# A change to a kernel

A Trainium2 kernel in raw Bass. Each change is traced through the code before it is run; then its result is given, and at the end why.

## The inputs

The reference program's inputs, by name, type and shape:

~~~text
L0_attn_x: float32 [8, 256, 128]
L0_attn_Wqa: float32 [128, 64]
L0_attn_Wqb: float32 [64, 128]
L0_attn_Wkva: float32 [128, 32]
L0_attn_Wkvb: float32 [32, 64]
L0_attn_Wout: float32 [128, 128]
L0_attn_bout: float32 [128]
L0_ffn_wqkv: float32 [2, 128, 1536]
L0_ffn_q_scale: float32 [2, 64]
L0_ffn_k_scale: float32 [2, 64]
L0_ffn_wo: float32 [2, 512, 128]
L0_ffn_ln_g: float32 [2, 128]
L0_ffn_ln_b: float32 [2, 128]
L0_ffn_w1: float32 [2, 128, 682]
L0_ffn_b1: float32 [2, 682]
L0_ffn_w2: float32 [2, 341, 128]
L0_ffn_b2: float32 [2, 128]
~~~

## The kernel

This version passes the check below. Parts that the changes do not touch are left out, as marked.

~~~python
import numpy as np
import concourse.bass as bass
from concourse import mybir
from contextlib import ExitStack
FP32 = mybir.dt.float32
BF16 = mybir.dt.bfloat16
ALU = mybir.AluOpType
ACT = mybir.ActivationFunctionType
AX = mybir.AxisListType
PARTS = 128
BATCH, SEQ, DIM = 8, 256, 128
TILES = SEQ // PARTS
A_HEADS, A_KV = 16, 4
A_D = DIM // A_HEADS
A_GROUP = A_HEADS // A_KV
A_QL, A_KVL = 64, 32
A_QK = A_HEADS + A_KV
A_SCALE = A_D ** -0.5
SPLIT = 3
A_STACK = SPLIT * SPLIT * A_D
DEPTH, HEADS, HD = 2, 8, 64
WINDOW = 64
INNER = HEADS * HD
PAIRS = HEADS // 2
QK_SCALE = 8.0
HID = int(DIM * 4 * 2 / 3)
HCH = [(c, min(PARTS, HID - c)) for c in range(0, HID, PARTS)]
NCH = len(HCH)
GROUPS = BATCH // 2
GT = 2 * TILES
EPS = 1e-5
TINY = 1e-24
NEG = -1e30
C_ID = 0
C_MA = C_ID + PARTS
# ... lines 36 to 38 left out
C_RA = C_MB1 + B1K
C_RB = C_RA + 2 * TILES * A_D
C_END = C_RB + 2 * TILES * 2 * HD
def shape_constants():
# ... lines 43 to 65 left out
    for n, (lo, hi) in enumerate(((cos, cos), (-sin, sin))):
        tab = np.concatenate([lo, hi], 1)
        both = np.stack([tab * np.tile(scale, 2), tab / np.tile(scale, 2)], 1).astype(f)
# ... lines 69 to 71 left out
ONE = 1
class Own:
    def __init__(self, eng, sem, per):
        self.eng, self.sem, self.per, self.n, self.base = eng, sem, per, 0, 0
    def begin(self, index):
        self.base, self.n = index * self.per, 0
    def end(self):
        assert self.n == self.per, (self.sem.name, self.n, self.per)
    def step(self, ins):
        self.n += 1
        ins.then_inc(self.sem, 1)
        self.eng.wait_ge(self.sem, self.base + self.n)
def build_program(nc, a, out):
    ctx = ExitStack()
    with ctx:
        def sb(name, shape, dt=FP32):
            return ctx.enter_context(nc.sbuf_tensor(name, shape, dt))
        def pb(name, shape, dt=FP32):
            return ctx.enter_context(nc.psum_tensor(name, shape, dt))
        def sem(name):
            return ctx.enter_context(nc.semaphore(name))
# ... lines 93 to 111 left out
        A_W = DIM + 2 * A_KV * A_D
# ... lines 113 to 184 left out
        bank = [pb(f"bank{i}", [PARTS, 1024]) for i in range(4)]
# ... lines 186 to 189 left out
        def S(name):
            if name not in names:
                names[name] = sem(name)
            return names[name]
        block = ctx.enter_context(nc.Block())
        def plain(eng):
            eng.sem_inc(S("plain"), 1)
        def full(i):
            return bank[i // 2][:, (i % 2) * 512:(i % 2) * 512 + 512]
        sc_a = [bank[0], bank[1]]
        USES_A = [(0, 0, 8), (1, 0, 4), (1, 4, 4), (0, 8, 8), (1, 8, 4), (1, 12, 4)]
        NUA = len(USES_A)
# ... lines 202 to 204 left out
        def keys_a(qt):
            return (qt + 1) * PARTS
        def p_slice_a(qt, h):
            return p_a[:, h, 0:PARTS] if qt == 0 else p_a[:, h, PARTS:PARTS + SEQ]
        USES_B = [(0, (0, 2, 4, 6)), (0, (1, 3, 5, 7)), (1, (0, 2)), (1, (1, 3)), (1, (4, 6)), (1, (5, 7))]
        NUB = len(USES_B)
# ... lines 211 to 214 left out
        def keys_b(qt):
            return PARTS if qt == 0 else B1K
        def p_slice_b(par, qt, h):
            return p_b0[par][:, h, :] if qt == 0 else p_b1[par][:, h, WINDOW:SEQ]
        def done(x, per, first):
            return per * x if first else per * (x - 1)
        lnf = [full(0), full(1)]
        up = [[full(2), full(3)], [full(4), full(5)]]
# ... lines 223 to 261 left out
        FFN_LOADS = 1 + 3 * NCH + 3
        @block.tensor
        def _(t):
            for name in ("a_xnT a_qkv a_st a_sc a_pT a_pv a_oT a_y a_h0T b_qk b_vp b_trT b_sc b_pT b_pv b_y f_h f_ty f_up "
                         "f_down").split():
                t.sem_inc(S(name), ONE)
# ... lines 268 to 274 left out
            t.wait_ge(S("consts_cast"), 1)
            def a_norm_t(b, first=False):
                t.wait_ge(S("a_xn"), ONE + b + 1)
                if not first:
                    t.wait_ge(S("a_h0T_out"), ONE + b - 1)
                for n in range(TILES):
                    m = t.transpose(misc_a[:, n * PARTS:(n + 1) * PARTS], xn[:, n, :], ident)
                m.then_inc(S("a_xnT"), 1)
            def a_proj(b):
                t.wait_ge(S("a_xnT_out"), ONE + b + 1)
                for n in range(TILES):
                    m = t.matmul(misc_a[:, n * A_W:(n + 1) * A_W], xnT[:, n * PARTS:(n + 1) * PARTS], w_a[:, :],
                                 start=True, stop=True)
                m.then_inc(S("a_qkv"), 1)
# ... lines 289 to 356 left out
                if more:
                    t.wait_ge(S("a_rope"), ONE + b + 2)
                else:
                    t.wait_ge(S("a_h0T_out"), ONE + b)
                for n in range(TILES):
                    m = t.transpose(misc_a[:, n * PARTS:(n + 1) * PARTS], o_a[:, n, :], ident)
                m.then_inc(S("a_oT"), 1)
                t.wait_ge(S("a_oT_out"), ONE + b + 1)
                for n in range(TILES):
                    m = t.matmul(misc_a[:, n * DIM:(n + 1) * DIM], oT_a[:, n * PARTS:(n + 1) * PARTS], wout[:, :],
                                 start=True, stop=True)
                m.then_inc(S("a_y"), 1)
            def a_h0(b):
                t.wait_ge(S("a_h0"), ONE + b + 1)
                for n in range(TILES):
                    m = t.transpose(misc_a[:, n * PARTS:(n + 1) * PARTS], z_a[:, n, :], ident)
                m.then_inc(S("a_h0T"), 1)
            def a_body(b, more):
                a_scores(b, 0)
                a_scores(b, 1)
                if more:
                    a_norm_t(b + 1)
                a_scores(b, 2)
                a_scores(b, 3)
                if more:
                    a_proj(b + 1)
                for h in range(4):
                    a_turn_p(b, h)
                    if h >= 1:
                        a_values(b, h - 1)
                a_scores(b, 4)
                for h in range(4, 8):
                    a_turn_p(b, h)
                    a_values(b, h - 1)
                a_scores(b, 5)
                for h in range(8, A_HEADS):
                    a_turn_p(b, h)
                    a_values(b, h - 1)
                a_values(b, A_HEADS - 1)
                if more:
                    a_stack_t(b + 1)
                a_out(b, more)
                a_h0(b)
            t.wait_ge(S("w_ready"), 2)
            a_norm_t(0, first=True)
            a_proj(0)
            a_stack_t(0)
            with t.Fori(0, BATCH - 1) as b:
                a_body(b, True)
            a_body(BATCH - 1, False)
            def b_proj(i, n):
                if n == 0:
                    t.wait_ge(S("b_hT"), ONE + 2 * i + 2)
                    t.wait_ge(S("b_trT_out"), ONE + 4 * i)
                else:
                    t.wait_ge(S("b_rot"), ONE + 2 * i + 1)
                for c in range(2):
                    m = t.matmul(pj[:, c * INNER:(c + 1) * INNER], hT[:, n * PARTS:(n + 1) * PARTS],
                                 wqkv[:, c * INNER:(c + 1) * INNER], start=True, stop=True)
                m.then_inc(S("b_qk"), 1)
            def b_v(i):
                t.wait_ge(S("b_rot"), ONE + 2 * i + 2)
                for n in range(TILES):
                    m = t.matmul(pj[:, n * INNER:(n + 1) * INNER], hT[:, n * PARTS:(n + 1) * PARTS],
                                 wqkv[:, 2 * INNER:3 * INNER], start=True, stop=True)
                    m.then_inc(S("b_vp"), 1)
            def b_turn_qk(i, n):
                t.wait_ge(S("b_qkr"), ONE + 2 * i + n + 1)
                for c in range(2):
                    if n == 0:
                        t.wait_ge(S("b_v"), ONE + 2 * i + c + 1)
                    else:
                        t.wait_ge(S("b_trT_out"), ONE + 4 * i + c + 1)
                    for p in range(PAIRS):
                        m = t.transpose(pj[:, c * 512 + p * PARTS:c * 512 + (p + 1) * PARTS],
                                        rc[:, n, c, p * PARTS:(p + 1) * PARTS], ident)
                    m.then_inc(S("b_trT"), 1)
            def b_scores(x, par, u):
                qt, heads = USES_B[u]
                nk = keys_b(qt)
                if u == 0:
                    t.wait_ge(S("b_trT_out"), ONE + 4 * x + 4)
                t.wait_ge(S("b_exp"), ONE + x * NUB + (u - 2 if u >= 2 else 0))
                dst = sc_b[u % 3]
                mask = mask_b0[:, :, :] if qt == 0 else mask_b1[:, :, :]
                k0, k1 = (0, PARTS) if qt == 0 else (WINDOW, SEQ)
                t.matmul(dst[:, 0:len(heads) * nk], ident_h[:, :], mask.rearrange("p a b -> p (a b)"),
                         start=True, stop=False, skip_group_check=True)
                for n, h in enumerate(heads):
                    r = (h % 2) * HD
                    m = t.matmul(dst[:, n * nk:(n + 1) * nk],
                                 qkT[par][r:r + HD, 0, h // 2, qt * PARTS:(qt + 1) * PARTS],
                                 qkT[par][r:r + HD, 1, h // 2, k0:k1], start=False, stop=True,
                                 skip_group_check=True)
                m.then_inc(S("b_sc"), 1)
            def b_turn_p(i, par, h):
                t.wait_ge(S("b_p"), ONE + i * HEADS + h + 1)
                t.wait_ge(S("b_pT_act" if h % 2 == 0 else "b_pT_dve"), ONE + i * (HEADS // 2) + h // 2)
                dst = pt_b[h % 2]
                t.transpose(dst[:, 0:PARTS], p_b0[par][:, h, :], ident)
                for kb in range(2):
                    m = t.transpose(dst[:, (kb + 1) * PARTS:(kb + 2) * PARTS],
                                    p_b1[par][:, h, kb * PARTS:(kb + 1) * PARTS], ident)
                m.then_inc(S("b_pT"), 1)
            def b_values(i, par, p):
                t.wait_ge(S("b_pT_act"), ONE + i * (HEADS // 2) + p + 1)
                t.wait_ge(S("b_pT_dve"), ONE + i * (HEADS // 2) + p + 1)
                if p == 0:
                    t.wait_ge(S("b_x"), ONE + i)
                if p == 2:
                    t.wait_ge(S("b_o"), ONE + 2 * i + 1)
                for kb in range(2):
                    q0 = kb * PARTS
                    for k in range(2):
                        h = 2 * p + k
                        src = pT_b[:, h % 4, 0:SEQ] if kb == 0 else pT_b[:, h % 4, SEQ:SEQ + PARTS]
                        m = t.matmul(ov_b[k * HD:(k + 1) * HD, (p % 2) * SEQ + q0:(p % 2) * SEQ + SEQ],
                                     v_b[par][:, kb, h * HD:(h + 1) * HD], src, start=(kb == 0), stop=(kb == 1),
                                     skip_group_check=True)
                m.then_inc(S("b_pv"), 1)
            def b_out(i):
                t.wait_ge(S("b_o"), ONE + 2 * i + 2)
                for p in range(PAIRS):
                    m = t.matmul(ov_b[:, 0:SEQ], wo[:, p, :], oT_b[:, p, :], start=(p == 0), stop=(p == PAIRS - 1))
                m.then_inc(S("b_y"), 1)
            def b_step(i, par, one, two):
                nxt = 1 - par
                if one:
                    b_v(i + 1)
                b_turn_p(i, par, 0)
                b_turn_p(i, par, 1)
                if one:
                    b_turn_qk(i + 1, 0)
                b_values(i, par, 0)
                b_turn_p(i, par, 2)
                b_turn_p(i, par, 3)
                if one:
                    b_turn_qk(i + 1, 1)
                b_values(i, par, 1)
                if one:
                    b_scores(i + 1, nxt, 0)
                if two:
                    b_proj(i + 2, 0)
                if one:
                    b_scores(i + 1, nxt, 1)
                b_turn_p(i, par, 4)
                b_turn_p(i, par, 5)
                if one:
                    b_scores(i + 1, nxt, 2)
                b_values(i, par, 2)
                b_turn_p(i, par, 6)
                b_turn_p(i, par, 7)
                if one:
                    b_scores(i + 1, nxt, 3)
                b_values(i, par, 3)
                if two:
                    b_proj(i + 2, 1)
                if one:
                    b_scores(i + 1, nxt, 4)
                b_out(i)
                if one:
                    b_scores(i + 1, nxt, 5)
            def f_norm_t(i):
                t.wait_ge(S("f_hT"), ONE + 4 * i + 4)
                t.wait_ge(S("f_y"), ONE + i)
                for n in range(GT):
                    m = t.transpose(lnf[0][:, n * PARTS:(n + 1) * PARTS], hTf[:, n // TILES, (n % TILES) * PARTS:(n % TILES + 1) * PARTS], ident)
                m.then_inc(S("f_h"), 1)
            def f_back_t(i):
                t.wait_ge(S("f_y"), ONE + i + 1)
                t.wait_ge(S("f_yT"), ONE + i)
                for n in range(GT):
                    m = t.transpose(lnf[1][:, n * PARTS:(n + 1) * PARTS], yf[:, n, :], ident)
                m.then_inc(S("f_ty"), 1)
            def f_up(i, c):
                if c == 0:
                    t.wait_ge(S("f_yT"), ONE + i + 1)
                h0, n = HCH[c]
                use = i * NCH + c
                if c < 2:
                    t.wait_ge(S("f_act"), ONE + i * NCH)
                else:
                    t.wait_ge(S("f_act"), ONE + i * NCH + c - 1)
                for half in range(2):
                    col = (1 - half) * HID + h0
                    m = t.matmul(up[half][c % 2][0:n, :], w1[:, col:col + n], yfT[:, :], start=True, stop=True)
                    m.then_inc(S("f_up"), 1)
            def f_down(i, c):
                h0, n = HCH[c]
                t.wait_ge(S("f_act"), ONE + i * NCH + c + 1)
                if c == 0:
                    t.wait_ge(S("f_x"), ONE + i)
                m = t.matmul(down[:, :], w2[0:n, c, :], act[0:n, c, :], start=(c == 0), stop=(c == NCH - 1))
                if c == NCH - 1:
                    m.then_inc(S("f_down"), 1)
            def f_body(i, more):
                f_up(i, 0)
                f_up(i, 1)
                if more:
                    f_norm_t(i + 1)
                f_up(i, 2)
                f_down(i, 0)
                f_down(i, 1)
                f_down(i, 2)
                if more:
                    f_back_t(i + 1)
            with t.Fori(0, DEPTH) as l:
                i0 = l * BATCH
                t.wait_ge(ld_att, l * 64 + 64)
                t.wait_ge(S("a_h0T_out"), ONE + BATCH)
                t.wait_ge(S("f_x"), ONE + l * GROUPS)
                b_proj(i0, 0)
                b_proj(i0, 1)
                b_v(i0)
                b_turn_qk(i0, 0)
                b_turn_qk(i0, 1)
                b_proj(i0 + 1, 0)
                b_proj(i0 + 1, 1)
                for u in range(NUB):
                    b_scores(i0, 0, u)
                with t.Fori(0, (BATCH - 2) // 2) as j:
                    b_step(i0 + 2 * j, 0, True, True)
# ... lines 579 to 582 left out
                t.wait_ge(ld_ffn, (l + 1) * (16 * FFN_LOADS))
                t.wait_ge(S("b_x"), ONE + i0 + BATCH)
                f_norm_t(g0)
                f_back_t(g0)
# ... lines 587 to 596 left out
        def _(s):
            for name in ("a_xnT_out a_st_out a_exp a_pT_act a_oT_out a_h0T_out b_hT b_sq b_v b_trT_out b_exp b_pT_act b_o "
                         "f_hT f_yT f_gate").split():
                s.sem_inc(S(name), ONE)
# ... lines 601 to 607 left out
            def a_xnT(b):
                s.wait_ge(S("a_xnT"), ONE + b + 1)
                s.wait_ge(S("a_qkv"), ONE + b)
                s.activation(xnT[:, :], misc_a[:, 0:SEQ], ACT.Copy).then_inc(S("a_xnT_out"), 1)
            def a_stack_out(b):
                k = 0
                for n in range(TILES):
                    for h0 in range(0, A_QK, 8):
                        hs = min(8, A_QK - h0)
                        s.wait_ge(S("a_st"), ONE + b * 6 + k + 1)
                        if k == 0:
                            s.wait_ge(S("a_sc"), ONE + b * NUA)
                        src = pt_a[k % 2].bitcast(BF16)[0:A_STACK, 0:hs * PARTS].rearrange("p (h q) -> p h q", h=hs)
                        s.activation(qkT_a[:, h0:h0 + hs, n * PARTS:(n + 1) * PARTS], src, ACT.Copy)\
                            .then_inc(S("a_st_out"), 1)
                        k += 1
            def a_exp(b, u):
                qt, h0, nh = USES_A[u]
                s.wait_ge(S("a_sc"), ONE + b * NUA + u + 1)
                s.wait_ge(S("a_nm"), ONE + b * NUA + u + 1)
                if u == 0:
                    s.wait_ge(S("a_pT"), ONE + b * A_HEADS)
                nk = keys_a(qt)
                for i in range(nh):
                    m = s.activation(p_slice_a(qt, h0 + i), sc_a[u % 2][:, i * nk:(i + 1) * nk], ACT.Exp,
                                     bias=nm_a[:, qt, h0 + i:h0 + i + 1], scale=A_SCALE,
                                     accum_out=sum_a[:, qt, h0 + i:h0 + i + 1])
                m.then_inc(S("a_exp"), 1)
            def a_pT_out(b, h):
                s.wait_ge(S("a_pT"), ONE + b * A_HEADS + h + 1)
                if h >= 4:
                    s.wait_ge(S("a_pv"), ONE + b * A_HEADS + h - 3)
                s.activation(pT_a[:, h % 4, :], pt_a[h % 2][:, 0:PARTS + SEQ], ACT.Copy).then_inc(S("a_pT_act"), 1)
            def a_tail(b):
                s.wait_ge(S("a_oT"), ONE + b + 1)
                s.activation(oT_a[:, :], misc_a[:, 0:SEQ], ACT.Copy).then_inc(S("a_oT_out"), 1)
                s.wait_ge(S("a_h0T"), ONE + b + 1)
                s.activation(xT[:, bass.ds(b, 1), :].rearrange("p o s -> p (o s)"), misc_a[:, 0:SEQ], ACT.Copy)\
                    .then_inc(S("a_h0T_out"), 1)
# ... lines 647 to 660 left out
                    a_pT_out(b, h)
                if more:
                    a_stack_out(b + 1)
                a_tail(b)
            a_xnT(0)
            a_stack_out(0)
            with s.Fori(0, BATCH - 1) as b:
                a_body(b, True)
            a_body(BATCH - 1, False)
            def b_hT(i, b):
                s.wait_ge(S("b_vp"), ONE + 2 * i)
                src = xT[:, bass.ds(b, 1), :].rearrange("p o s -> p (o s)")
                s.activation(hT[0:64, :], src[0:64, :], ACT.Copy).then_inc(S("b_hT"), 1)
                s.activation(hT[64:128, 1:SEQ], src[64:128, 0:SEQ - 1], ACT.Copy).then_inc(S("b_hT"), 1)
            def b_sq(i, n):
                s.wait_ge(S("b_qk"), ONE + 2 * i + n + 1)
                s.wait_ge(S("b_ss"), ONE + 2 * i + n)
                s.activation(sq[:, :, :].rearrange("p c n -> p (c n)"), pj[:, :], ACT.Square).then_inc(S("b_sq"), 1)
            def b_v(x, par, first=False):
                for n in range(TILES):
                    s.wait_ge(S("b_vp"), ONE + 2 * x + n + 1)
                    if n == 0:
                        s.wait_ge(S("b_pv"), ONE + done(x, PAIRS, first))
                    s.activation(v_b[par][:, n, :], pj[:, n * INNER:(n + 1) * INNER], ACT.Copy).then_inc(S("b_v"), 1)
            def b_qkT(x, par, n, first=False):
                for c in range(2):
                    s.wait_ge(S("b_trT"), ONE + 4 * x + 2 * n + c + 1)
                    if n == 0 and c == 0:
                        s.wait_ge(S("b_sc"), ONE + done(x, NUB, first))
                    s.activation(qkT[par][:, c, :, n * PARTS:(n + 1) * PARTS],
                                 pj[:, c * 512:(c + 1) * 512].rearrange("p (a q) -> p a q", a=PAIRS),
                                 ACT.Copy).then_inc(S("b_trT_out"), 1)
            def b_exp(x, par, u, first=False):
                qt, heads = USES_B[u]
                s.wait_ge(S("b_sc"), ONE + x * NUB + u + 1)
                s.wait_ge(S("b_nm"), ONE + x * NUB + u + 1)
                if u == 0:
                    s.wait_ge(S("b_pT"), ONE + done(x, HEADS, first))
                nk = keys_b(qt)
                for n, h in enumerate(heads):
                    m = s.activation(p_slice_b(par, qt, h), sc_b[u % 3][:, n * nk:(n + 1) * nk], ACT.Exp,
                                     bias=nm_b[par][:, qt, h:h + 1], scale=r_q8[par][:, qt, h:h + 1],
                                     accum_out=sum_b[par][:, qt, h:h + 1])
                m.then_inc(S("b_exp"), 1)
            def b_pT_out(i, h):
                s.wait_ge(S("b_pT"), ONE + i * HEADS + h + 1)
                if h >= 4:
                    s.wait_ge(S("b_pv"), ONE + i * PAIRS + h // 2 - 1)
                s.activation(pT_b[:, h % 4, :], pt_b[h % 2][:, 0:PARTS + SEQ], ACT.Copy).then_inc(S("b_pT_act"), 1)
            def b_o(i, k):
                s.wait_ge(S("b_pv"), ONE + i * PAIRS + 2 * k + 2)
                s.wait_ge(S("b_y"), ONE + i)
                s.activation(oT_b[:, 2 * k:2 * k + 2, :], ov_b[:, :].rearrange("p (a q) -> p a q", a=2), ACT.Copy)\
                    .then_inc(S("b_o"), 1)
            def b_step(i, b, par, one, two):
                nxt = 1 - par
                if one:
                    b_v(i + 1, nxt)
                b_pT_out(i, 0)
                if one:
                    b_qkT(i + 1, nxt, 0)
                b_pT_out(i, 2)
                if one:
                    b_qkT(i + 1, nxt, 1)
                if two:
                    b_hT(i + 2, b + 2)
                if one:
                    b_exp(i + 1, nxt, 0)
                if two:
                    b_sq(i + 2, 0)
                b_pT_out(i, 4)
                b_o(i, 0)
                if one:
                    b_exp(i + 1, nxt, 1)
                b_pT_out(i, 6)
                if one:
                    b_exp(i + 1, nxt, 2)
                    b_exp(i + 1, nxt, 3)
                b_o(i, 1)
                if two:
                    b_sq(i + 2, 1)
                if one:
                    b_exp(i + 1, nxt, 4)
                    b_exp(i + 1, nxt, 5)
            def f_hT(i, g):
                s.wait_ge(S("f_h"), ONE + i)
                src = xT[:, bass.ds(g * 2, 2), :]
                for n in range(2):
                    s.activation(hTf[0:64, n, :], src[0:64, n, :], ACT.Copy).then_inc(S("f_hT"), 1)
                    s.activation(hTf[64:128, n, 1:SEQ], src[64:128, n, 0:SEQ - 1], ACT.Copy).then_inc(S("f_hT"), 1)
            def f_yT(i):
                s.wait_ge(S("f_ty"), ONE + i + 1)
                s.wait_ge(S("f_up"), ONE + i * (2 * NCH))
                s.activation(yfT[:, :], lnf[1], ACT.Identity, bias=ln_b[:, 0:1], scale=ln_g[:, 0:1])\
                    .then_inc(S("f_yT"), 1)
            def f_gate(i, c):
                h0, n = HCH[c]
                s.wait_ge(S("f_up"), ONE + i * (2 * NCH) + 2 * c + 1)
                s.wait_ge(S("f_act"), ONE + i * NCH)
                s.activation(gate[0:n, c, :], up[0][c % 2][0:n, :], ACT.Gelu, bias=b1[0:n, 1, c:c + 1])\
                    .then_inc(S("f_gate"), 1)
            def f_body(i, g, more):
                if more:
                    f_hT(i + 1, g + 1)
                for c in range(NCH):
                    f_gate(i, c)
                if more:
                    f_yT(i + 1)
            with s.Fori(0, DEPTH) as l:
                i0 = l * BATCH
                s.wait_ge(S("b_zero"), 2)
                s.wait_ge(S("f_x"), ONE + l * GROUPS)
                s.wait_ge(S("a_h0T_out"), ONE + BATCH)
                b_hT(i0, 0)
                b_sq(i0, 0)
                b_sq(i0, 1)
                b_v(i0, 0, first=True)
                b_qkT(i0, 0, 0, first=True)
                b_qkT(i0, 0, 1, first=True)
                b_hT(i0 + 1, 1)
                b_sq(i0 + 1, 0)
                b_sq(i0 + 1, 1)
                for u in range(NUB):
                    b_exp(i0, 0, u, first=True)
                with s.Fori(0, (BATCH - 2) // 2) as j:
                    b_step(i0 + 2 * j, 2 * j, 0, True, True)
                    b_step(i0 + 2 * j + 1, 2 * j + 1, 1, True, True)
                b_step(i0 + (BATCH - 2), BATCH - 2, 0, True, False)
                b_step(i0 + (BATCH - 1), BATCH - 1, 1, False, False)
                g0 = l * GROUPS
                s.wait_ge(ld_ffn, (l + 1) * (16 * FFN_LOADS))
                s.wait_ge(S("b_x"), ONE + i0 + BATCH)
                f_hT(g0, 0)
                f_yT(g0)
                with s.Fori(0, GROUPS - 1) as g:
# ... lines 796 to 798 left out
        def _(v):
            for name in ("a_ve a_xn a_rope a_nm a_pT_dve a_o a_ve2 a_h0 b_tab b_ss b_n2 b_rot b_r8 b_scq b_mx b_nm b_inv "
                         "b_p b_pT_dve b_x f_st f_mv f_ve f_y f_act f_x").split():
                v.sem_inc(S(name), ONE)
            v.memset(minus_half[:, :], -0.5).then_inc(S("half"), 1)
# ... lines 804 to 819 left out
            def bcast_heads(x, n, h, d):
                return x.unsqueeze(2).broadcast_to([PARTS, n, h, d])
# ... lines 822 to 834 left out
            def a_norm(b):
                src = x_all[:, bass.ds(b, 1), :, :].rearrange("p o t d -> p (o t) d")
                v.wait_ge(S("a_rs"), ONE + b + 1)
                v.wait_ge(S("a_xnT"), ONE + b)
                for n in range(TILES):
                    m = v.tensor_scalar(xn[:, n, :], src[:, n, :], mv[:, n, 0:1], rs1[:, n:n + 1],
                                        ALU.subtract, ALU.mult)
                m.then_inc(S("a_xn"), 1)
            def a_rope(b):
                v.wait_ge(S("a_qkv"), ONE + b + 1)
                v.wait_ge(S("a_sum"), ONE + b)
                v.wait_ge(S("a_v"), ONE + b)
                qkv = misc_a[:, 0:TILES * A_W].rearrange("p (t w) -> p t w", t=TILES)
                w = A_QK * A_D
                qk = qkv[:, :, 0:w].rearrange("p t (h d) -> p t h d", d=A_D)
                v.tensor_tensor(rope_c[:, :, :, :], qk, bcast_heads(cos_a, TILES, A_QK, A_D), ALU.mult)
                for k in range(2):
                    v.tensor_tensor(rope_s[:, :, :, k::2], qk[:, :, :, 1 - k::2],
                                    bcast_heads(sin_a[:, :, k::2], TILES, A_QK, A_D // 2), ALU.mult)
                v.tensor_copy(v_new[:, :, :], qkv[:, :, w:A_W]).then_inc(S("a_rope"), 1)
            def a_max(b, u):
                qt, h0, nh = USES_A[u]
                v.wait_ge(S("a_sc"), ONE + b * NUA + u + 1)
                if u == 0:
                    v.wait_ge(S("a_exp"), ONE + b * NUA)
                nk = keys_a(qt)
                own_s.step(v.tensor_reduce(mx_a[:, qt, h0:h0 + nh], sc_a[u % 2][:, :].rearrange("p (h k) -> p h k", k=nk),
                                           AX.X, ALU.max))
                v.tensor_scalar(nm_a[:, qt, h0:h0 + nh], mx_a[:, qt, h0:h0 + nh], -A_SCALE, None, ALU.mult)\
                    .then_inc(S("a_nm"), 1)
            def a_pT_out(b, h):
                v.wait_ge(S("a_pT"), ONE + b * A_HEADS + h + 1)
                if h >= 4:
                    v.wait_ge(S("a_pv"), ONE + b * A_HEADS + h - 3)
                v.tensor_copy(pT_a[:, h % 4, :], pt_a[h % 2][:, 0:PARTS + SEQ]).then_inc(S("a_pT_dve"), 1)
            def a_o(b):
                v.wait_ge(S("a_exp"), ONE + b * NUA + NUA)
                own_s.step(v.reciprocal(inv_a[:, :, :], sum_a[:, :, :]))
                v.wait_ge(S("a_pv"), ONE + b * A_HEADS + A_HEADS)
                v.wait_ge(S("a_oT"), ONE + b)
                m = v.tensor_tensor(o_a[:, :, :].rearrange("p t (h d) -> p t h d", d=A_D),
                                    ov_a[:, 0:TILES * DIM].rearrange("p (t h d) -> p t h d", t=TILES, d=A_D),
                                    inv_a[:, :, :].unsqueeze(3).broadcast_to([PARTS, TILES, A_HEADS, A_D]), ALU.mult)
                m.then_inc(S("a_o"), 1)
# ... lines 879 to 903 left out
                    else:
                        for n in range(TILES):
                            m = v.tensor_scalar(z_a[:, n, :], z_a[:, n, :], mv2[:, n, 0:1], rs2[:, n:n + 1],
                                                ALU.subtract, ALU.mult)
                        m.then_inc(S("a_h0"), 1)
                own_t.end()
            def a_body(b, more):
                own_s.begin(b)
                a_max(b, 0)
                if more:
                    a_stats(b + 1, ld_x)
                a_max(b, 1)
                if more:
                    a_norm(b + 1)
                a_max(b, 2)
                a_max(b, 3)
                if more:
                    a_rope(b + 1)
                a_pT_out(b, 1)
                a_pT_out(b, 3)
                a_max(b, 4)
                a_pT_out(b, 5)
                a_pT_out(b, 7)
                a_max(b, 5)
                for h in range(9, A_HEADS, 2):
                    a_pT_out(b, h)
                a_o(b)
                a_tail(b)
            v.wait_ge(S("half"), 1)
            a_stats(0, ld_x0)
            a_norm(0)
            a_rope(0)
            with v.Fori(0, BATCH - 1) as b:
                a_body(b, True)
            a_body(BATCH - 1, False)
            def l_tables(l):
                v.wait_ge(ld_att, l * 64 + 64)
                v.wait_ge(S("b_rot"), ONE + l * (BATCH * TILES))
                for n in range(TILES):
                    v.tensor_tensor(tab_c[:, n, :, :], rot_raw[:, 0, n, :, :], scales[:, :, :], ALU.mult)
                    for k in range(2):
                        o = slice(k * (HD // 2), (k + 1) * (HD // 2))
                        p = slice((1 - k) * (HD // 2), (2 - k) * (HD // 2))
                        m = v.tensor_tensor(tab_s[:, n, :, o], rot_raw[:, 1, n, :, o], scales[:, :, p], ALU.mult)
                m.then_inc(S("b_tab"), 1)
                v.wait_ge(S("b_tab"), ONE + l + 1)
            def b_norms(i, n):
                v.wait_ge(S("b_sq"), ONE + 2 * i + n + 1)
                v.wait_ge(S("b_r"), ONE + 2 * i)
                v.tensor_reduce(ss[:, n, :], sq[:, :, :].rearrange("p c (h d) -> p (c h) d", d=HD), AX.X, ALU.add)\
                    .then_inc(S("b_ss"), 1)
                v.wait_ge(S("b_ss"), ONE + 2 * i + n + 1)
                v.tensor_scalar(ss[:, n, :], ss[:, n, :], TINY, None, ALU.max).then_inc(S("b_n2"), 1)
            def b_rot(i, n):
                v.wait_ge(S("b_trT"), ONE + 4 * i)
                v.wait_ge(S("b_qkr"), ONE + 2 * i)
                src = pj[:, :].rearrange("p (c h d) -> p c h d", c=2, d=HD)
                v.tensor_tensor(rc[:, n, :, :].rearrange("p c (h d) -> p c h d", d=HD), src,
                                tab_c[:, n, :, :].unsqueeze(2).broadcast_to([PARTS, 2, HEADS, HD]), ALU.mult)
                dst = rs[:, n, :, :].rearrange("p c (h d) -> p c h d", d=HD)
                for k in range(2):
                    o = slice(k * (HD // 2), (k + 1) * (HD // 2))
                    p = slice((1 - k) * (HD // 2), (2 - k) * (HD // 2))
                    m = v.tensor_tensor(dst[:, :, :, o], src[:, :, :, p],
                                        tab_s[:, n, :, o].unsqueeze(2).broadcast_to([PARTS, 2, HEADS, HD // 2]), ALU.mult)
                m.then_inc(S("b_rot"), 1)
            def b_r8(x, par, first=False):
                v.wait_ge(S("b_r"), ONE + 2 * x + 2)
                v.wait_ge(S("b_exp"), ONE + done(x, NUB, first))
                v.tensor_scalar(r_q8[par][:, :, :], r_qk[:, :, 0:HEADS], QK_SCALE, None, ALU.mult)\
                    .then_inc(S("b_r8"), 1)
            def b_max(x, par, u):
                qt, heads = USES_B[u]
                nk = keys_b(qt)
                v.wait_ge(S("b_sc"), ONE + x * NUB + u + 1)
                hs = slice(heads[0], heads[-1] + 1, 2)
                v.tensor_reduce(mx_b[par][:, qt, hs],
                                sc_b[u % 3][:, 0:len(heads) * nk].rearrange("p (h k) -> p h k", k=nk),
                                AX.X, ALU.max).then_inc(S("b_mx"), 1)
                v.wait_ge(S("b_mx"), ONE + x * NUB + u + 1)
                v.scalar_tensor_tensor(out=nm_b[par][:, qt, hs], in0=mx_b[par][:, qt, hs], scalar=-1.0,
                                       in1=r_q8[par][:, qt, hs], op0=ALU.mult, op1=ALU.mult).then_inc(S("b_nm"), 1)
            def b_probs(i, par, k):
                v.wait_ge(S("b_exp"), ONE + i * NUB + (4 if k == 0 else 6))
                h0 = 4 * k
                v.reciprocal(inv_b[par][:, :, h0:h0 + 4], sum_b[par][:, :, h0:h0 + 4]).then_inc(S("b_inv"), 1)
                v.wait_ge(S("b_inv"), ONE + 2 * i + k + 1)
                for h in range(h0, h0 + 4):
                    for qt in range(2):
                        m = v.tensor_scalar(p_slice_b(par, qt, h), p_slice_b(par, qt, h),
                                            inv_b[par][:, qt, h:h + 1], None, ALU.mult)
                    m.then_inc(S("b_p"), 1)
            def b_pT_out(i, h):
                v.wait_ge(S("b_pT"), ONE + i * HEADS + h + 1)
                if h >= 4:
                    v.wait_ge(S("b_pv"), ONE + i * PAIRS + h // 2 - 1)
                v.tensor_copy(pT_b[:, h % 4, :], pt_b[h % 2][:, 0:PARTS + SEQ]).then_inc(S("b_pT_dve"), 1)
            def b_x(i, b):
                v.wait_ge(S("b_y"), ONE + i + 1)
                x = xT[:, bass.ds(b, 1), :].rearrange("p o s -> p (o s)")
                v.tensor_tensor(x, ov_b[:, 0:SEQ], x, ALU.add).then_inc(S("b_x"), 1)
            def b_step(i, b, par, one, two):
                nxt = 1 - par
                b_probs(i, par, 0)
                b_pT_out(i, 1)
                b_probs(i, par, 1)
                b_pT_out(i, 3)
                if one:
                    b_max(i + 1, nxt, 0)
                if two:
                    b_norms(i + 2, 0)
                    b_rot(i + 2, 0)
                b_pT_out(i, 5)
                if one:
                    b_max(i + 1, nxt, 1)
                    b_max(i + 1, nxt, 2)
                b_pT_out(i, 7)
                if one:
                    b_max(i + 1, nxt, 3)
                if two:
                    b_norms(i + 2, 1)
                    b_rot(i + 2, 1)
                if one:
                    b_max(i + 1, nxt, 4)
                    b_max(i + 1, nxt, 5)
                b_x(i, b)
                if two:
                    b_r8(i + 2, par)
            def f_stats(i):
                v.wait_ge(S("f_h"), ONE + i + 1)
                for n in range(GT):
                    m = v.bn_stats(stf[:, n, :], lnf[0][:, n * PARTS:(n + 1) * PARTS])
                m.then_inc(S("f_st"), 1)
                v.wait_ge(S("f_st"), ONE + i + 1)
                plain(v)
                for n in range(GT):
                    m = v.bn_aggr(mvf[:, n, :], stf[:, n, :])
                m.then_inc(S("f_mv"), 1)
                v.wait_ge(S("f_mv"), ONE + i + 1)
                v.tensor_scalar(vef[:, :], mvf[:, :, 1], EPS, None, ALU.add).then_inc(S("f_ve"), 1)
            def f_norm(i):
                v.wait_ge(S("f_rs"), ONE + i + 1)
                v.wait_ge(S("f_ty"), ONE + i)
                for n in range(GT):
                    m = v.tensor_scalar(yf[:, n, :], lnf[0][:, n * PARTS:(n + 1) * PARTS], mvf[:, n, 0:1],
                                        rsf[:, n:n + 1], ALU.subtract, ALU.mult)
                m.then_inc(S("f_y"), 1)
            def f_act(i, c):
                h0, n = HCH[c]
                v.wait_ge(S("f_up"), ONE + i * (2 * NCH) + 2 * c + 2)
                v.wait_ge(S("f_gate"), ONE + i * NCH + c + 1)
                v.wait_ge(S("f_down"), ONE + i)
                v.scalar_tensor_tensor(out=act[0:n, c, :], in0=up[1][c % 2][0:n, :], scalar=b1[0:n, 0, c:c + 1],
                                       in1=gate[0:n, c, :], op0=ALU.add, op1=ALU.mult).then_inc(S("f_act"), 1)
            def f_x(i, g):
                v.wait_ge(S("f_down"), ONE + i + 1)
                x = xT[:, bass.ds(g * 2, 2), :].rearrange("p o s -> p (o s)")
                v.scalar_tensor_tensor(out=x, in0=down[:, :], scalar=b2[:, 0:1], in1=x, op0=ALU.add, op1=ALU.add)\
                    .then_inc(S("f_x"), 1)
            def f_body(i, g, more):
                f_act(i, 0)
                f_act(i, 1)
                if more:
                    f_stats(i + 1)
                f_act(i, 2)
                if more:
                    f_norm(i + 1)
                f_x(i, g)
            with v.Fori(0, DEPTH) as l:
                i0 = l * BATCH
                l_tables(l)
                for x, par in ((i0, 0), (i0 + 1, 1)):
                    for n in range(TILES):
                        b_norms(x, n)
                        b_rot(x, n)
                    b_r8(x, par, first=(par == 0))
                for u in range(NUB):
                    b_max(i0, 0, u)
                with v.Fori(0, (BATCH - 2) // 2) as j:
                    b_step(i0 + 2 * j, 2 * j, 0, True, True)
                    b_step(i0 + 2 * j + 1, 2 * j + 1, 1, True, True)
                b_step(i0 + (BATCH - 2), BATCH - 2, 0, True, False)
                b_step(i0 + (BATCH - 1), BATCH - 1, 1, False, False)
                g0 = l * GROUPS
                v.wait_ge(ld_ffn, (l + 1) * (16 * FFN_LOADS))
                f_stats(g0)
                f_norm(g0)
                with v.Fori(0, GROUPS - 1) as g:
                    f_body(g0 + g, g, True)
                f_body(g0 + (GROUPS - 1), GROUPS - 1, False)
            for g in range(GROUPS):
                v.wait_ge(S("last_t"), g + 1)
                for n in range(GT):
                    m = v.bn_stats(stl[:, g, n, :], full(g)[:, n * PARTS:(n + 1) * PARTS])
            m.then_inc(S("last_st"), 1)
            v.wait_ge(S("last_st"), 1)
            for g in range(GROUPS):
                for n in range(GT):
                    m = v.bn_aggr(mvl[:, g, n, :], stl[:, g, n, :])
            m.then_inc(S("last_mv"), 1)
            v.wait_ge(S("last_mv"), 1)
            v.tensor_scalar(vel[:, :], mvl[:, :, :, 1].rearrange("p g t -> p (g t)"), EPS, None, ALU.add)\
                .then_inc(S("last_ve"), 1)
            v.wait_ge(S("last_rs"), 1)
            for g in range(GROUPS):
                for n in range(GT):
                    m = v.tensor_scalar(xl[:, g, n, :], full(g)[:, n * PARTS:(n + 1) * PARTS], mvl[:, g, n, 0:1],
                                        rsl[:, g * GT + n:g * GT + n + 1], ALU.subtract, ALU.mult)
                m.then_inc(S("last_n"), 1)
                v.wait_ge(S("last_n"), g + 1)
                v.tensor_tensor(xl[:, g, :, :], xl[:, g, :, :],
                                x_all[:, 2 * g:2 * g + 2, :, :].rearrange("p b t d -> p (b t) d"), ALU.add)\
                    .then_inc(S("last_done"), 1)
        @block.gpsimd
        def _(g):
            for name in ("a_rs a_sum a_stack a_v a_rs2 b_r b_add b_qkr f_rs").split():
                g.sem_inc(S(name), ONE)
            g.wait_ge(S("half"), 1)
            def a_rs(b):
                g.wait_ge(S("a_ve"), ONE + b + 1)
                g.tensor_tensor(rs1[:, :], ve[:, :], minus_half[:, 0:TILES], ALU.pow).then_inc(S("a_rs"), 1)
            def a_split(b):
                own.begin(b)
                g.wait_ge(S("a_rope"), ONE + b + 1)
                g.wait_ge(S("a_st"), ONE + b * 6)
                g.tensor_tensor(rest[:, :, :, :], rope_c[:, :, :, :], rope_s[:, :, :, :], ALU.add)\
                    .then_inc(S("a_sum"), 1)
                g.wait_ge(S("a_sum"), ONE + b + 1)
                plain(g)
                for i in range(SPLIT):
                    for n in range(TILES):
                        for h0, h1, dst in ((0, A_HEADS, stack[:, n, 0:A_HEADS, i, :, :]),
                                            (A_HEADS, A_QK, stack[:, n, A_HEADS:A_QK, :, i, :])):
                            m = g.tensor_copy(dst, rest[:, n, h0:h1, :].unsqueeze(2)
                                              .broadcast_to([PARTS, h1 - h0, SPLIT, A_D]))
# ... lines 1139 to 1148 left out
            def a_v(b):
                g.wait_ge(S("a_rope"), ONE + b + 1)
                g.wait_ge(S("a_pv"), ONE + b * A_HEADS)
                plain(g)
                g.tensor_copy(v_a[:, :, :], v_new[:, :, :]).then_inc(S("a_v"), 1)
            def a_rs2(b):
                for k in range(2):
                    g.wait_ge(S("a_ve2"), ONE + 2 * b + k + 1)
                    g.tensor_tensor(rs2[:, :], ve2[:, :], minus_half[:, 0:TILES], ALU.pow).then_inc(S("a_rs2"), 1)
# ... lines 1158 to 1167 left out
            def b_norm(i, n):
                g.wait_ge(S("b_n2"), ONE + 2 * i + n + 1)
                g.wait_ge(S("b_r8"), ONE + i)
                g.tensor_tensor(r_qk[:, n, :], ss[:, n, :], minus_half[:, :], ALU.pow).then_inc(S("b_r"), 1)
                g.wait_ge(S("b_rot"), ONE + 2 * i + n + 1)
                g.tensor_tensor(rc[:, n, :, :], rc[:, n, :, :], rs[:, n, :, :], ALU.add).then_inc(S("b_add"), 1)
                g.wait_ge(S("b_add"), ONE + 2 * i + n + 1)
                k = rc[:, n, 1, :].rearrange("p (h d) -> p h d", d=HD)
                g.tensor_tensor(k, k, r_qk[:, n, HEADS:2 * HEADS].unsqueeze(2).broadcast_to([PARTS, HEADS, HD]),
                                ALU.mult).then_inc(S("b_qkr"), 1)
# ... lines 1178 to 1187 left out
_INS = ["L0_attn_x", "L0_attn_Wqa", "L0_attn_Wqb", "L0_attn_Wkva", "L0_attn_Wkvb", "L0_attn_Wout", "L0_attn_bout",
        "L0_ffn_wqkv", "L0_ffn_q_scale", "L0_ffn_k_scale", "L0_ffn_wo", "L0_ffn_ln_g", "L0_ffn_ln_b", "L0_ffn_w1",
        "L0_ffn_b1", "L0_ffn_w2", "L0_ffn_b2"]
def kernel(**inputs):
# ... lines 1192 to 1197 left out
    for name in _INS:
        x = _np.ascontiguousarray(inputs[name])
        arrays[f"in_{name}_dram"] = x
        args[name] = nc.dram_tensor(f"in_{name}_dram", x.shape, _mybir.dt.from_np(x.dtype), kind="ExternalInput").ap()
    arrays["consts_dram"] = shape_constants()
    args["consts"] = nc.dram_tensor("consts_dram", arrays["consts_dram"].shape, _mybir.dt.float32,
                                    kind="ExternalInput").ap()
    out = nc.dram_tensor("out_dram", (BATCH, SEQ, DIM), _mybir.dt.float32, kind="ExternalOutput").ap()
# ... lines 1206 to 1209 left out
~~~

## The check

Each version is built for the chip and then run in the instruction-level simulator with its race detector on. The run must end, and the outputs must be finite and agree with the reference within bounds. A version can fail by a data race, a semaphore race, a deadlock, NaN or inf, wrong values, a read of memory that it has not written, or a refusal by the build. The simulator fills memory that was never written with NaN and refuses most reads of bytes that still belong to an earlier tile.

## Change 1, to the kernel above

~~~diff
--- before.py
+++ after.py
@@ -481,40 +481,37 @@
                 m.then_inc(S("b_y"), 1)
             def b_step(i, par, one, two):
                 nxt = 1 - par
-                if one:
-                    b_v(i + 1)
                 b_turn_p(i, par, 0)
                 b_turn_p(i, par, 1)
                 if one:
-                    b_turn_qk(i + 1, 0)
+                    b_v(i + 1)
                 b_values(i, par, 0)
                 b_turn_p(i, par, 2)
                 b_turn_p(i, par, 3)
                 if one:
-                    b_turn_qk(i + 1, 1)
+                    b_turn_qk(i + 1, 0)
                 b_values(i, par, 1)
-                if one:
-                    b_scores(i + 1, nxt, 0)
-                if two:
-                    b_proj(i + 2, 0)
-                if one:
-                    b_scores(i + 1, nxt, 1)
                 b_turn_p(i, par, 4)
                 b_turn_p(i, par, 5)
                 if one:
-                    b_scores(i + 1, nxt, 2)
+                    b_turn_qk(i + 1, 1)
                 b_values(i, par, 2)
                 b_turn_p(i, par, 6)
                 b_turn_p(i, par, 7)
-                if one:
+                if two:
+                    b_proj(i + 2, 0)
+                b_values(i, par, 3)
+                if one:
+                    b_scores(i + 1, nxt, 0)
+                    b_scores(i + 1, nxt, 1)
+                b_out(i)
+                if one:
+                    b_scores(i + 1, nxt, 2)
                     b_scores(i + 1, nxt, 3)
-                b_values(i, par, 3)
                 if two:
                     b_proj(i + 2, 1)
                 if one:
                     b_scores(i + 1, nxt, 4)
-                b_out(i)
-                if one:
                     b_scores(i + 1, nxt, 5)
             def f_norm_t(i):
                 t.wait_ge(S("f_hT"), ONE + 4 * i + 4)
@@ -714,29 +711,24 @@
                     .then_inc(S("b_o"), 1)
             def b_step(i, b, par, one, two):
                 nxt = 1 - par
+                b_pT_out(i, 0)
                 if one:
                     b_v(i + 1, nxt)
-                b_pT_out(i, 0)
+                b_pT_out(i, 2)
                 if one:
                     b_qkT(i + 1, nxt, 0)
-                b_pT_out(i, 2)
+                b_pT_out(i, 4)
+                b_o(i, 0)
                 if one:
                     b_qkT(i + 1, nxt, 1)
+                b_pT_out(i, 6)
                 if two:
                     b_hT(i + 2, b + 2)
-                if one:
-                    b_exp(i + 1, nxt, 0)
-                if two:
                     b_sq(i + 2, 0)
-                b_pT_out(i, 4)
-                b_o(i, 0)
-                if one:
-                    b_exp(i + 1, nxt, 1)
-                b_pT_out(i, 6)
-                if one:
-                    b_exp(i + 1, nxt, 2)
-                    b_exp(i + 1, nxt, 3)
                 b_o(i, 1)
+                if one:
+                    for u in range(4):
+                        b_exp(i + 1, nxt, u)
                 if two:
                     b_sq(i + 2, 1)
                 if one:
@@ -957,6 +949,7 @@
             def b_rot(i, n):
                 v.wait_ge(S("b_trT"), ONE + 4 * i)
                 v.wait_ge(S("b_qkr"), ONE + 2 * i)
+                v.wait_ge(S("b_sq"), ONE + 2 * i + n + 1)
                 src = pj[:, :].rearrange("p (c h d) -> p c h d", c=2, d=HD)
                 v.tensor_tensor(rc[:, n, :, :].rearrange("p c (h d) -> p c h d", d=HD), src,
                                 tab_c[:, n, :, :].unsqueeze(2).broadcast_to([PARTS, 2, HEADS, HD]), ALU.mult)
@@ -1004,31 +997,32 @@
                 v.tensor_tensor(x, ov_b[:, 0:SEQ], x, ALU.add).then_inc(S("b_x"), 1)
             def b_step(i, b, par, one, two):
                 nxt = 1 - par
-                b_probs(i, par, 0)
                 b_pT_out(i, 1)
                 b_probs(i, par, 1)
-                b_pT_out(i, 3)
-                if one:
+                for h in (3, 5, 7):
+                    b_pT_out(i, h)
+                if two:
+                    b_rot(i + 2, 0)
+                if one:
+                    b_r8(i + 1, nxt)
                     b_max(i + 1, nxt, 0)
+                    b_max(i + 1, nxt, 1)
+                b_x(i, b)
+                if one:
+                    b_max(i + 1, nxt, 2)
                 if two:
                     b_norms(i + 2, 0)
-                    b_rot(i + 2, 0)
-                b_pT_out(i, 5)
-                if one:
-                    b_max(i + 1, nxt, 1)
-                    b_max(i + 1, nxt, 2)
-                b_pT_out(i, 7)
                 if one:
                     b_max(i + 1, nxt, 3)
                 if two:
-                    b_norms(i + 2, 1)
                     b_rot(i + 2, 1)
                 if one:
                     b_max(i + 1, nxt, 4)
                     b_max(i + 1, nxt, 5)
-                b_x(i, b)
                 if two:
-                    b_r8(i + 2, par)
+                    b_norms(i + 2, 1)
+                if one:
+                    b_probs(i + 1, nxt, 0)
             def f_stats(i):
                 v.wait_ge(S("f_h"), ONE + i + 1)
                 for n in range(GT):
@@ -1072,13 +1066,14 @@
             with v.Fori(0, DEPTH) as l:
                 i0 = l * BATCH
                 l_tables(l)
-                for x, par in ((i0, 0), (i0 + 1, 1)):
+                for x in (i0, i0 + 1):
                     for n in range(TILES):
+                        b_rot(x, n)
                         b_norms(x, n)
-                        b_rot(x, n)
-                    b_r8(x, par, first=(par == 0))
+                b_r8(i0, 0, first=True)
                 for u in range(NUB):
                     b_max(i0, 0, u)
+                b_probs(i0, 0, 0)
                 with v.Fori(0, (BATCH - 2) // 2) as j:
                     b_step(i0 + 2 * j, 2 * j, 0, True, True)
                     b_step(i0 + 2 * j + 1, 2 * j + 1, 1, True, True)
~~~

### Trace

1. The diff in order.
 - Tensor `b_step`: reorders `b_v`, `b_turn_qk`, `b_proj`, `b_scores` and `b_out`. It touches pj, `sc_b`, `pt_b`, `ov_b` and semaphores b_vp, b_trT, b_qk, b_sc, b_y.
 - Scalar `b_step`: `b_pT_out(i,0)` goes before `b_v`; hT and sq of i+2 go after `b_pT_out(i,6)`; exp 0..3 go after `b_o(i,1)`.
 - `b_rot`: gains a wait on b_sq.
 - Vector `b_step`: `b_probs(i+1,0)` moves to the end of step i, `b_r8(i+1)` into step i, rot before norms, and `b_x` between max 1 and max 2.
 - Vector prologue: rot before norms, one `b_r8(i0)`, and a new `b_probs(i0,0,0)`.

2. Counts. r8 was 0 and 1 in the prologue plus 2..7. It is now 0 in the prologue plus 1..7 from `if one` at i=0..6, again eight per layer. probs order is (0,0) in the prologue, then (i,1),(i+1,0) per step, and (7,1) last. `b_inv` waits of `ONE + 2 * i + k + 1` therefore meet 1,2,3,...,16, and `b_p` rises by head in the same order. rot and norms keep sixteen each per layer.

3. Does the new order of rot and norms leave pj read too early? rot(x,n) now waits b_sq >= ONE+2x+n+1. `b_sq` itself waited b_qk >= ONE+2x+n+1, so the projection has landed and ScalarE has left the bank. `b_proj(x,1)` waits b_rot >= ONE+2x+1, which now includes that square. `b_v(x)` waits b_rot >= ONE+2x+2, which covers both squares. No pair of engines meets in pj.

4. Prologue by hand, i0=0. proj(0,0), sq(0,0), rot(0,0), norms(0,0) giving b_ss 1. proj(0,1) needs rot 1; sq(0,1) needs b_ss 1; rot(0,1), norms(0,1). Gpsimd `b_norm(0,n)` waits b_r8 >= ONE+0 and runs. rot(1,0) waits trT 4 and qkr 2, both from item 0; norms(1,0) waits b_r 2. Does norms(1,1) need `b_norm(1,0)`, which waits for r8(0)? It asks only b_r >= 2, so the vector queue reaches `b_r8(i0, 0, first=True)`. Maxes 0..5 and exps follow, and probs(0,0) needs exp 4. No loop. For l=1 the offsets are b_r 16, trT 32 and r8 8, the last supplied by r8(7) in step 6.

5. Middle step i=2, first half, values above ONE.
 - Tensor turn_p 0,1 need b_p 17,18, from probs(2,0) at the end of step 1. `b_v(3)` needs b_rot 8, from step 1.
 - values 0 needs act 9, dve 9 and b_x 2. Scalar runs pT_out 0, then `b_v(3)`; vector runs pT_out 1, then probs(2,1), which needs b_exp 18 from step 1.
 - turn_qk(3,0) needs b_qkr 7. `b_norm(3,0)` waits b_n2 7 and b_r8 3; r8(2) and norms(3,0) were in step 1.
 - values 1 needs pT_out 2 and 3. turn_p 4,5 need probs(2,1), dve 10 and act 10. `b_o(2,0)` needs pv 10, from values 1.
 - turn_qk(3,1) waits trT_out 13 and 14 from scalar `b_qkT(3,0)`, which precedes pT_out 4.
 - values 2 needs act 11, dve 11 and b_o 5, none of which needs scalar's `b_qkT(3,1)`.

6. Second half of i=2. `b_proj(4,0)` needs b_hT 10 and trT_out 16. Scalar does qkT(3,1), pT_out 6 (needs turn_p 6 and pv 10), then hT(4), which waits b_vp 8. None needs values 3, which stands after the projection, so that suspicion of a cycle closes. Scalar sq(4,0) waits b_ss 8, from norms(3,1) in step 1. `b_o(2,1)` needs pv 12, from values 3.

7. Vector: rot(4,0) waits trT 16, qkr 8 and sq 9, all available. r8(3) waits b_r 8 and b_exp 12. max(3,0), max(3,1), then `b_x(2)` needs b_y 3. `b_out` comes after scores 0,1 and needs b_o 6; scores 0,1 ask only b_exp 18. Scores 3 needs exp(3,0), which needs max(3,0), before `b_x`. Scalar exp 2 needs max 2, after `b_x`; the tensor queue has by then issued `b_out` and scores 2.

8. Is sq(4,1) stuck? It needs proj(4,1), after scores 3, and b_ss 9 from norms(4,0), placed after max 2. norms(4,0) waits sq 9 and b_r 8. max 3 and exp 3 follow, then sq(4,1), then rot(4,1). Scores 4 and 5 need exp 20 and 21. norms(4,1), then probs(3,0) waits b_exp 22, i.e. exp(3,3). Acyclic.

9. Steps 6 and 7. For i=6, rot, norms, proj and hT drop out; r8(7) has b_r 16 from step 5. For i=7 only turns, values, `b_out`, probs(7,1) and `b_x` remain. `b_x(7)` still follows every bank reader by b_y and b_o, so the ffn use of the banks keeps its ordering.

10. Buffers rewritten at new places.
 - `r_q8[nxt]`: r8(i+1) waits b_exp 6i, so exp(i-1) has finished reading. `r_qk`: `b_norm(i+2,0)` waits b_r8 i+2, so r8(i+1) has read it.
 - `ss` and `sq`: guarded by b_r 2(i+2) and by b_ss.
 - `rc` and `rs`: trT 4(i+2) covers the transposes, qkr 2(i+2) covers gpsimd.
 - `hT`: b_vp 2(i+2), with both projections of i+1 earlier in PE order. `v_b[nxt]`: pv 4i. `qkT[nxt]`: b_sc 6i.
 - `ov_b`: values 0 waits b_x i; values 2 waits b_o 2i+1.

11. Same-engine read after write: r8(i+1) is now directly before max(i+1,0), whose `in1=r_q8`. The Trainium skill (VectorE, DRAIN) says a read just behind a write can be stale without a semaphore or an intervening DVE op. Here the reduce stands between, and its completion is waited for by `v.wait_ge(S("b_mx"), ...)` before the read. ScalarE and VectorE queues are strict FIFO by the PSUM page, and the reduce is behind r8. ScalarE's exp gets r_q8 through b_nm. This closes.

12. probs(i+1,0) now runs beside exp(i+1,4) and exp(i+1,5). Those write p and sum for heads 4..7 at qt 1; probs touches heads 0..3, complete after uses 0..3. The qt 0 values of heads 0..3 come from uses 0 and 1. Disjoint and ordered. The later probs(i+1,1) waits count 6.

13. The gpsimd caller of `b_norm` and the tensor calls at lines 579 to 582 are left out and not judged. No new operand, dtype or allocation appears.

14. Forecast: a pass. The riskiest new access is the `r_q8` read right after `b_r8(i+1, nxt)`, closed by the b_mx wait on the reduce between them. Next is rot reading pj ahead of norms, closed by the added b_sq wait.

Verdict before the run: it passes the check (chance of passing: 87 in 100).

### Result

The version passed the check.

## Why change 1 passed

A near version failed with a data race:

~~~text
PsumBankConflict: PSUM bank conflict (core 0): Activation READ(bank0) and the earlier DVE READ(bank0) both use PSUM bank 0, partitions 0-31, and nothing orders them: the earlier instruction is DVE instruction #420 and engine Activation is only synchronized with DVE instructions through #411.
Prior Instruction I-3099 : DVE TensorTensor out=[dt.float32@rs_set+32:[[2048, 128], [64, 16], [1, 32]]] in=[dt.float32@bank0_set:[[1024, 128], [64, 16], [1, 32]], dt.float32@tab_s_set+32:[[256, 128], [64, 2], [0, 8], [1, 32]]] op=AluOpType.mult  update:S[b_rot]++1
[cut]
~~~

From that version to this one:

~~~diff
--- before.py
+++ after.py
@@ -411,5 +411,4 @@
                 else:
                     t.wait_ge(S("b_rot"), ONE + 2 * i + 1)
-                    t.wait_ge(S("b_sq"), ONE + 2 * i + 1)
                 for c in range(2):
                     m = t.matmul(pj[:, c * INNER:(c + 1) * INNER], hT[:, n * PARTS:(n + 1) * PARTS],
@@ -418,5 +417,4 @@
             def b_v(i):
                 t.wait_ge(S("b_rot"), ONE + 2 * i + 2)
-                t.wait_ge(S("b_sq"), ONE + 2 * i + 2)
                 for n in range(TILES):
                     m = t.matmul(pj[:, n * INNER:(n + 1) * INNER], hT[:, n * PARTS:(n + 1) * PARTS],
@@ -952,5 +950,5 @@
                 v.wait_ge(S("b_trT"), ONE + 4 * i)
                 v.wait_ge(S("b_qkr"), ONE + 2 * i)
-                v.wait_ge(S("b_qk"), ONE + 2 * i + n + 1)
+                v.wait_ge(S("b_sq"), ONE + 2 * i + n + 1)
                 src = pj[:, :].rearrange("p (c h d) -> p c h d", c=2, d=HD)
                 v.tensor_tensor(rc[:, n, :, :].rearrange("p c (h d) -> p c h d", d=HD), src,
~~~

The easiest break is in `pj`. ScalarE squares it in `b_sq`, VectorE reads it in `b_rot`, and the change now calls `b_rot` before `b_norms`.

In the passing kernel `b_norms` came first. Its wait `S("b_sq"), ONE + 2 * i + n + 1` stood ahead of `b_rot` on VectorE, so the square had finished. The change removes that cover, and the wait added in `b_rot` restores it: `v.wait_ge(S("b_sq"), ONE + 2 * i + n + 1)`. The square itself follows `b_qk`, so the projection is covered too.

In the near version the wait added in `b_rot` was for `b_qk`; its waits on `b_sq` stood on TensorE, ahead of the next write of `pj`. Both engines were then released by the same projection and could read together. Its message names this pair: an Activation READ of bank0 against DVE I-3099, a TensorTensor from bank0 into `rs` that updates `b_rot`. The Activation instruction is not identified; it is likely the `ACT.Square`.

The message decides that two unordered reads count as a bank conflict. The Trainium skill's PSUM page agrees: ScalarE and VectorE reads of one bank and quadrant raise `PSUM_COLLISION` on trn2. Neither version was run on a chip.

The trace in hindsight. The forecast was right. Step 3 decided it, by following `b_qk` to `b_sq` to `b_rot` in `pj`; step 14 ranked it second, behind `r_q8`, though the near run failed on it.

Step 7 is false in "scores 0,1 ask only b_exp 18": `b_scores(3, ..., 0)` also waits for `b_trT_out` at 16 above ONE, already met by `b_proj(4, 0)`. Step 9 is false in "only turns, values, `b_out`, probs(7,1) and `b_x` remain": `b_pT_out` and `b_o` remain too.

Steps 4, 5, 7 and 8 rest on the left-out Pool caller of `b_norm`, and step 9 on the left-out last tensor calls. In the simulator the pass settles the doubts about a cycle and about `r_q8`.

To carry over. When a reordering moves a PSUM read ahead of a call whose wait had covered it, check that the moved read is still ordered with the other engine's accesses to that bank, even if both accesses are reads.
